# A change to a kernel

A Trainium2 kernel in raw Bass. Each change is traced through the code before it is run; then its result is given, and at the end why.

## The inputs

From the reference program:

~~~python
kernel_name = 'mk_gnn_preln_d4_gnn_r32_ca0c15'
~~~

The reference program's inputs, by name, type and shape:

~~~text
x: float32 [3125, 256]
src: int32 [53125]
dst: int32 [53125]
edge_attr_64: float32 [53125, 64]
L0_gnn_Wp1: float32 [256, 256]
L0_gnn_bp1: float32 [256]
L0_gnn_Wm1: float32 [256, 512]
L0_gnn_bm1: float32 [256]
L0_gnn_Wm2: float32 [256, 512]
L0_gnn_bm2: float32 [256]
L0_gnn_Wm3: float32 [256, 512]
L0_gnn_bm3: float32 [256]
L0_gnn_ln2_g: float32 [256]
L0_gnn_ln2_b: float32 [256]
L0_gnn_ln3_g: float32 [256]
L0_gnn_ln3_b: float32 [256]
L1_gnn_W_dis: float32 [16, 256]
L2_gnn_W1: float32 [256, 256]
L2_gnn_b1: float32 [256]
L2_gnn_W2: float32 [256, 256]
L2_gnn_b2: float32 [256]
L3_gnn_W1: float32 [320, 256]
L3_gnn_b1: float32 [256]
L3_gnn_W2: float32 [256, 256]
L3_gnn_b2: float32 [256]
L3_gnn_Wg: float32 [320, 256]
L3_gnn_bg: float32 [256]
L3_gnn_gamma: float32 [256]
L3_gnn_beta: float32 [256]
~~~

## The kernel

This version passes the check below. Parts that the changes do not touch are left out, as marked.

~~~python
import concourse.bass as bass
from concourse import mybir
from contextlib import ExitStack
N_NODES, N_EDGES, D, D_EDGE, D_Q = 3125, 53125, 256, 64, 16
P = 128
TILES = (N_NODES + P - 1) // P
ROWS = TILES * P
STEPS = 416
EDGES = P * STEPS
# ... lines 10 to 15 stand in the diff
BIG = 3.0e38
EPS = 1e-5
W_TAB = [D, D, D, D + D_Q, D, 2 * D]
W_STATE = [D, D, D, D + 2, D, D]
MAX, WSUM, SUM, MLP = "max", "weighted sum", "sum", "gated mlp"
KIND = [MAX, MAX, MAX, WSUM, SUM, MLP]
(M_PROJ, M_A_H, M_A_P, M_B_H, M_B_P, M_C_H, M_C_P, M_Q, M_S_H, M_S_P, M_EDGE) = range(11)
POOLED = (M_A_P, M_B_P, M_C_P, M_S_P)
BY_DVE = POOLED + (M_S_H,)
WGT_AT = {M_PROJ: 0, M_A_H: 2, M_A_P: 4, M_B_H: 6, M_B_P: 8, M_C_H: 10, M_C_P: 12, M_S_H: 14, M_S_P: 16}
BIASES = {M_PROJ: [0], M_A_H: [1], M_B_H: [2], M_C_H: [3], M_S_H: [4, 5], M_EDGE: [6, 7]}
B_CORE = 8
STAGE_W = {M_Q: D_Q, M_EDGE: 2 * D}
def build(nc, dram, out):
    f32, i32, bf16, f32r = mybir.dt.float32, mybir.dt.int32, mybir.dt.bfloat16, mybir.dt.float32r
    ALU, ACT, AX = mybir.AluOpType, mybir.ActivationFunctionType, mybir.AxisListType
    ds = bass.ds
    ctx = ExitStack()
    with ctx:
        def sb(name, shape, dt=f32):
            return ctx.enter_context(nc.sbuf_tensor(name, shape, dt))
        def sem(name):
            return ctx.enter_context(nc.semaphore(name))
        X = sb("X", [P, TILES * D])
        H = sb("H", [P, TILES * D])
        PG_W = STEPS * D_Q
        PG = sb("PG", [P, PG_W])
# ... lines 43 to 45 left out
        wgt = sb("wgt", [P, 18, D])
# ... lines 47 to 51 left out
        bias = sb("bias", [P, 9 * D], f32r)
# ... lines 53 to 56 left out
        iota_lo = sb("iota_lo", [P, P], bf16)
        iota_hi = sb("iota_hi", [P, TILES], bf16)
        zeros = sb("zeros", [P, D + 2])
        aT = sb("aT", [P, 2, 2, P])
        idx = sb("idx", [P, IDX_RING * G], i32)
# ... lines 62 to 70 left out
        rstd = sb("rstd", [P, TILES])
        nmr = sb("nmr", [P, TILES])
# ... lines 73 to 78 left out
        icnt = sb("icnt", [P, TILES])
# ... lines 80 to 96 left out
        after = RING * G * D + TILES * D
        tri = arena[:, after:after + P]
        dst_lo = arena[:, after + P:after + P + STEPS // 2].bitcast(bf16)
        dst_hi = arena[:, after + P + STEPS // 2:after + P + STEPS].bitcast(bf16)
# ... lines 101 to 109 left out
        raw_bias = state[:, 0:9, 0:D]
# ... lines 111 to 113 left out
        tp = [ctx.enter_context(nc.psum_tensor(f"tp{i}", [P, 512], f32)) for i in range(2)]
        mm_pair = ctx.enter_context(nc.psum_tensor("mm_pair", [P, 1024], f32))
        mm = [mm_pair[:, 0:512], mm_pair[:, 512:1024]]
        core = [ctx.enter_context(nc.psum_tensor(f"core{i}", [P, 512], f32)) for i in range(2)]
# ... lines 118 to 124 stand in the diff
        prep_step = sem("prep_step")
        idx_in = [sem(f"idx_in{i}") for i in range(IDX_RING)]
        rows_in = [sem(f"rows_in{i}") for i in range(RING)]
        state_done = sem("state_done")
# ... lines 129 to 139 left out
        tp_ready, at_ready, mm_ready, mm_used = (sem(n) for n in ("tp_ready", "at_ready", "mm_ready", "mm_used"))
        out_act, out_dve = sem("out_act"), sem("out_dve")
        stats_done = sem("stats_done")
        node_step = sem("node_step")
        var_ready, sd_ready, norm_ready = sem("var_ready"), sem("sd_ready"), sem("norm_ready")
        h_norm = sem("h_norm")
        tab_out = [sem(f"tab_out{i}") for i in range(5)]
        tab5_out = [sem(f"tab5_out{i}") for i in range(4)]
        bias_set, wattr_set, w2_in = sem("bias_set"), sem("wattr_set"), sem("w2_in")
        h_sum, h_scaled, x_sum = sem("h_sum"), sem("h_scaled"), sem("x_sum")
        mix_total, mix_inv, mix_share, mix_pooled = (sem(f"mix_{n}") for n in ("total", "inv", "share", "pooled"))
        relu_done = sem("relu_done")
# ... lines 152 to 157 left out
        pace = sem("pace")
        y_out = sem("y_out")
        block = ctx.enter_context(nc.Block())
# ... lines 161 to 166 stand in the diff
        def wait_paced(eng, s, v):
            wait(eng, s, v)
            if not isinstance(v, int):
                eng.sem_inc(pace)
        def tiles(eng, body, peel=1):
            for k in range(4 * peel):
                body(k, k % 4)
            with eng.Fori(peel, TILES // 4) as r:
                for i in range(4):
                    body(r * 4 + i, i)
            body(TILES - 1, 0)
        def groups(eng, body, unroll):
            for g in range(unroll):
                body(g, g)
            with eng.Fori(1, GROUPS // unroll) as r:
                for i in range(unroll):
                    body(r * unroll + i, i)
# ... lines 184 to 186 left out
        def earlier(g, slot, h, lag):
            d = (h - lag) // 2
            return g * 2 + (h - lag), g + d, (slot + d) % RING, (h - lag) % 2
        def used_rows(ps, g):
            return (msg_done, g * (G // 2)) if KIND[ps] == MLP else (state_done, ps * STEPS + g * G)
        def state_rows(ps):
            t = dram["states_wide"] if W_STATE[ps] > D else dram["states"]
            return t
        @block.sync
        def _(sp):
            for c in range(5):
# ... lines 198 to 205 stand in the diff
            for at, name in ((2, "w_l0a"), (6, "w_l0b"), (10, "w_l0c"), (14, "w_sage")):
                sp.dma_start(wgt[:, at:at + 4, :], dram[name]).then_inc(w_in, 16)
            for t, name in ((wq[:, :, :], "w_q"), (wedge[:, :, :], "w_edge")):
                sp.dma_start(t, dram[name]).then_inc(w_in, 16)
            for i in range(6):
                sp.dma_start(lnw[:, i, :], dram["ln"][i:i + 1, :].to_broadcast([P, D])).then_inc(w_in, 16)
            wait(sp, consts, 1)
            sp.dma_start(dram["states"][EDGES:EDGES + 1, :], zeros[0:1, 0:D]).then_inc(zero_out, 16)
            sp.dma_start(dram["states_wide"][EDGES:EDGES + 1, :], zeros[0:1, :]).then_inc(zero_out, 16)
            for i in range(2 * D_Q):
# ... lines 216 to 246 stand in the diff
                        load_attr(g, g)
                lag = 2 if KIND[ps] == MLP else 0
                def body(g, slot):
                    if lag and not (isinstance(g, int) and g + 2 > GROUPS):
                        wait(sp, attr_done, g + 1)
                        load_attr(g + 2, slot % 2)
                    if not isinstance(g, int) or g >= lag:
                        dump(g - lag, (slot - lag) % RING)
                        if not isinstance(g, int) or g - lag + IDX_RING < GROUPS:
                            wait(sp, *used_rows(ps, g - lag + 1))
# ... lines 257 to 276 stand in the diff
            sp.dma_start(dram["table3"].rearrange("(k p) w -> p k w", p=P)[:, :, D:D + D_Q], q_tiles).then_inc(tab_out[3], 16)
# ... lines 278 to 304 stand in the diff
            pool.memset(ones_sq[:, :], 1.0).then_inc(consts, 1)
            pool.memset(ident[:, :], 0.0).then_inc(consts, 1)
            pool.memset(tri, 1.0).then_inc(consts, 1)
            pool.memset(eps_t[:, :], EPS).then_inc(consts, 1)
            pool.memset(carryT[:, :, :], 0.0).then_inc(consts, 1)
            pool.iota(iota_lo[:, :], [[1, P]], base=0, channel_multiplier=0,
                      allow_small_or_imprecise_dtypes=True).then_inc(consts, 1)
            pool.iota(iota_hi[:, :], [[1, TILES]], base=0, channel_multiplier=0,
# ... lines 313 to 317 left out
            pool.memset(bias[:, :].bitcast(f32), 0.0).then_inc(consts, 1)
            pool.memset(bias_rows[:, :].bitcast(f32), 0.0).then_inc(consts, 1)
            pool.wait_ge(consts, 12)
            pool.affine_select(out=ident[:, :], in_=ident[:, :], compare_op=ALU.not_equal, fill=1.0,
                               base=0, pattern=[[-1, P]], channel_multiplier=1).then_inc(consts, 1)
            pool.affine_select(out=tri, in_=tri, compare_op=ALU.is_ge, fill=0.0,
# ... lines 324 to 330 stand in the diff
                else:
                    pool.wait_ge(tab_out[ps], 16 * count)
                per = GROUPS // IDX_RING
                def body(g, slot):
                    base = (ps * per + 1) * 16
                    wait_paced(pool, idx_in[slot], base if isinstance(g, int) else (g // IDX_RING) * 16 + base)
                    if not (isinstance(g, int) and g < RING):
                        wait_paced(pool, *used_rows(ps, g - (RING - 1)))
                    rs = slot % RING
                    for i in range(G):
                        pool.indirect_dma_start(RINGS[KIND[ps]][:, rs * G + i, 0:w], None, dram[f"table{ps}"],
                                                bass.IndirectOffsetOnAxis(idx[:, slot * G + i:slot * G + i + 1], 0)
                                                ).then_inc(rows_in[rs], 16)
                groups(pool, body, IDX_RING)
            def finish_pass(ps):
# ... lines 346 to 358 left out
                for k in range(TILES):
                    i, r = k % 4, k // 4
                    before = 16 * (ps * OF_SLOT[i] + r)
                    if before:
                        pool.wait_ge(pooled_in[i], before)
                    pool.indirect_dma_start(PG[:, k * w:k * w + w], None, t,
                                            bass.IndirectOffsetOnAxis(end_i[:, k:k + 1], 0)).then_inc(pooled_in[i], 16)
            for ps in range(6):
                if ps == 3:
                    for k in range(TILES):
# ... lines 369 to 375 stand in the diff
                    def add_beta(k, slot):
                        wait_paced(pool, h_norm, 5 * TILES + k + 1)
                        x = col(X, k, D)
                        pool.tensor_tensor(x, x, lnw[:, 5, :], ALU.add).then_inc(beta_added, 1)
                    tiles(pool, add_beta)
# ... lines 381 to 383 left out
        def _(pe):
            def stage(m, ready):
                w, base = STAGE_W.get(m, D), m * TILES
                used, used_base = consumer(m)
                src = PG if m in POOLED else H
                def transposes(k, slot):
                    ready(k, slot)
                    wait(pe, at_ready, base + max(k - 1, 0))
                    for c in range(2):
                        last = nc.tensor.transpose(tp[slot % 2][:, c * P:(c + 1) * P],
                                                   src[:, k * D + c * P:k * D + c * P + P], ident[:, :])
                    last.then_inc(tp_ready, 1)
                def multiply(k, slot):
                    wait(pe, at_ready, base + k + 1)
                    if k == 0 and m > 0:
                        before, before_base = consumer(m - 1)
                        wait(pe, before, before_base + TILES)
                    wait(pe, used, used_base + max(k - 1, 0))
                    o = mm[slot % 2][:, 0:w]
                    rows = BIASES.get(m, [])
                    for c in range(2):
                        rhs = wq[:, c, :] if m == M_Q else wedge[:, c, :] if m == M_EDGE else wgt[:, WGT_AT[m] + c, :]
                        last = nc.tensor.matmul(o, aT[:, slot % 2, c, :], rhs, start=(c == 0), stop=(c == 1 and not rows))
                    if m == M_EDGE:
                        last = nc.tensor.matmul(o, bias_rows[:, :], bias[:, rows[0] * D:(rows[-1] + 1) * D], start=False, stop=True)
                    else:
                        for n, b in enumerate(rows):
                            last = nc.tensor.matmul(o, bias_rows[:, :], bias[:, b * D:(b + 1) * D], start=False,
                                                    stop=(n == len(rows) - 1))
                    last.then_inc(mm_ready, 1)
                for k in range(TILES):
                    transposes(k, k % 4)
                    if k:
                        multiply(k - 1, (k - 1) % 4)
                multiply(TILES - 1, 0)
            def nothing(k, slot):
                pass
            def pooled(ps):
                def ready(k, slot):
                    n = OF_SLOT[slot]
                    wait(pe, pooled_in[slot], (k // 4) * 16 + 16 * (ps * n + 1))
                return ready
            def counts():
                o = tailU[:, 0:TILES]
                nc.tensor.matmul(o, ones_sq[:, :], zeros[:, 0:TILES], start=True, stop=False)
                def body(g, slot):
                    wait(pe, hot_done, g * G + G)
                    for i in range(G):
                        row = hot[:, slot * G + i, :]
                        last = nc.tensor.matmul(o, row[:, 0:P], row[:, P:P + TILES], start=False, stop=False)
                    last.then_inc(hot_used, 1)
# ... lines 435 to 442 left out
            def tail(ps):
                w = W_STATE[ps]
                pe.wait_ge(state_done, STEPS * (ps + 1))
# ... lines 446 to 455 left out
            def edge_mlp():
                pe.wait_ge(out_act, EDGE_BASE + TILES)
                pe.wait_ge(w2_in, 16)
                def attr_part(u, g, slot, h):
# ... lines 460 to 462 left out
                    for i in range(2):
                        rows = attr_split[:, slot % 2, (2 * h + i) * P:(2 * h + i + 1) * P]
# ... lines 465 to 484 left out
                def body(g, slot):
                    for h in range(2):
                        attr_part(g * 2 + h, g, slot, h)
                        for lag, part in ((1, hidden_T), (2, core_part)):
                            u, _, s, hh = earlier(g, slot, h, lag)
                            if not isinstance(u, int) or u >= 0:
                                part(u, s, hh)
                groups(pe, body, RING)
                hidden_T(PAIRS - 1, RING - 1, 1)
                core_part(PAIRS - 2, RING - 1, 0)
                core_part(PAIRS - 1, RING - 1, 1)
            pe.wait_ge(consts, 14)
            pe.wait_ge(bias_set, 4)
            stage(M_PROJ, lambda k, slot: wait(pe, h_norm, k + 1))
            pe.wait_ge(w_in, 16 * 12)
            stage(M_A_H, nothing)
            counts()
            tail(0)
            stage(M_A_P, pooled(0))
            stage(M_B_H, lambda k, slot: wait(pe, relu_done, k + 1))
            tail(1)
            stage(M_B_P, pooled(1))
            stage(M_C_H, lambda k, slot: wait(pe, out_dve, k + 1))
            tail(2)
            stage(M_C_P, pooled(2))
            stage(M_Q, lambda k, slot: wait(pe, h_norm, 3 * TILES + k + 1))
            tail(3)
            stage(M_S_H, lambda k, slot: wait(pe, h_norm, 4 * TILES + k + 1))
            tail(4)
            stage(M_S_P, pooled(4))
            stage(M_EDGE, lambda k, slot: wait(pe, h_norm, 5 * TILES + k + 1))
            pe.wait_ge(wattr_set, 2)
            edge_mlp()
# ... lines 518 to 524 stand in the diff
                    if isinstance(k, int):
                        wait(act, mm_ready, base + max(k - 1, 0))
                    else:
# ... lines 528 to 538 stand in the diff
                act.wait_ge(var_ready, n)
# ... lines 540 to 550 stand in the diff
                    nc.scalar.activation(col(dst, k, D), mm[slot % 2][:, 0:D], func).then_inc(out_act, 1)
                return output
            def relu_y(k, slot):
                wait(act, mm_used, consumer(M_A_P)[1] + k + 1)
                nc.scalar.activation(col(H, k, D), col(Y, k, D), ACT.Relu).then_inc(relu_done, 1)
            def weigh_rows():
                def body(g, slot):
                    wait(act, dot_done, g + 1)
                    wait(act, state_done, 3 * STEPS + (g - (RING - 1)) * G if not isinstance(g, int) else (3 * STEPS + (g - (RING - 1)) * G if g >= RING else 0))
                    for i in range(G):
                        s = slot * G + i
                        last = nc.scalar.activation(weighted[:, s, 0:D], ring_wide[:, s, 0:D], ACT.Copy,
                                                    scale=weighted[:, s, D:D + 1])
                        last.then_inc(wrow_done, 1)
                groups(act, body, RING)
            def edge_gates():
# ... lines 567 to 574 left out
                def hidden(u, slot, h):
                    wait(act, hT_ready, u + 1)
                    wait(act, core_ready, u - 1)
                    nc.scalar.activation(hidT[:, h, :], tp[h][:, :], ACT.Relu).then_inc(hT_done, 1)
                attr_high(0, 0)
                def body(g, slot):
                    for h in range(2):
                        u, _, s, hh = earlier(g, slot, h, 1)
                        if not isinstance(u, int) or u >= 0:
                            gate(u, s, hh)
                            hidden(u, s, hh)
                        if h == 0:
                            attr_high(g + 1, slot + 1)
# ... lines 588 to 599 stand in the diff
            stage(M_B_P, None)
            root(2)
            normalise(2, ACT.Identity, H, H)
            stage(M_C_H, product_to(M_C_H, Y, ACT.Copy))
            stage(M_C_P, None)
# ... lines 605 to 628 stand in the diff
        @block.vector
        def _(dve):
            v = nc.vector
# ... lines 632 to 636 left out
            at = {"base": 0, "n": 0}
            def chained(ins, wait=wait):
                at["n"] += 1
                ins.then_inc(node_step, 1)
                wait(dve, node_step, at["base"] + at["n"])
# ... lines 642 to 644 left out
            def moments(src, w, k):
                v.bn_stats(col(stat, k, 6), col(src, k, w, D)).then_inc(stats_done, 1)
            def pipeline(*parts):
                def body(k, slot, first=0):
                    for j, (part, done, base) in enumerate(parts):
                        if j < first or (isinstance(k, int) and k < j):
                            continue
                        if j:
                            wait(dve, parts[j - 1][1], parts[j - 1][2] + k - j + 1)
                        part(k - j, (slot - j) % 4).then_inc(done, 1)
                tiles(dve, body, peel=1 if len(parts) < 5 else 2)
                for j in range(1, len(parts)):
                    body(TILES - 1 + j, j % 4, first=j)
            def moments_of(src, w):
                return (lambda k, slot: v.bn_stats(col(stat, k, 6), col(src, k, w, D))), stats_done, 0
            norms = [0]
            def invert():
                norms[0] += 1
                dve.wait_ge(stats_done, TILES * norms[0])
                s3 = stat[:, :].rearrange("p (k c) -> p k c", c=6)
                mean_e, dev_e, mean_o, dev_o = (s3[:, :, c] for c in (1, 2, 4, 5))
                v.tensor_tensor(mv[:, 0, :], mean_e, mean_o, ALU.add).then_inc(node_step, 1)
                v.tensor_tensor(mv[:, 1, :], dev_e, dev_o, ALU.add).then_inc(node_step, 1)
                at["base"] += 2
                chained_once(v.tensor_tensor(sd[:, :], mean_e, mean_o, ALU.subtract))
                chained_once(v.tensor_tensor(sd[:, :], sd[:, :], sd[:, :], ALU.mult))
                chained_once(v.tensor_scalar(sd[:, :], sd[:, :], 0.25, None, ALU.mult))
                chained_once(v.scalar_tensor_tensor(out=mv[:, 1, :], in0=mv[:, 1, :], scalar=1.0 / D, in1=sd[:, :],
                                                    op0=ALU.mult, op1=ALU.add))
                v.engine_nop().then_inc(var_ready, 1)
                dve.wait_ge(sd_ready, norms[0])
                chained_once(v.reciprocal(rstd[:, :], sd[:, :]))
# ... lines 677 to 696 stand in the diff
            v.tensor_tensor(lo3, raw_wattr, hi3.bitcast(f32), ALU.subtract).then_inc(wattr_set, 1)
            dve.wait_ge(dst_in, 16)
            prep(v.memset(keep_sum[:, 0:1], 0.0))
            prep(v.tensor_tensor(keep_sum[:, 1:], dsti[:, 1:], dsti[:, 0:STEPS - 1], ALU.is_equal))
            v.tensor_scalar(keep_max[:, :], keep_sum[:, :], -1.0, BIG, ALU.add, ALU.mult).then_inc(masks_done, 1)
# ... lines 702 to 716 left out
            prep(v.scalar_tensor_tensor(out=tmp[:, 0, 0:1], in0=pcol[:, 3:4], scalar=-1.0, in1=pcol[:, 0:1],
                                        op0=ALU.add, op1=ALU.add))
            prep(v.tensor_copy(head_i[:, :], tmp[:, 0, 0:1]))
            prep(v.scalar_tensor_tensor(out=tmp[:, 1, 0:1], in0=pcol[:, 3:4], scalar=float(STEPS), in1=cont_sum[:, :],
                                        op0=ALU.is_equal, op1=ALU.mult))
            v.tensor_scalar(chain_sum[:, :], ident[:, :], tmp[:, 1, 0:1], None, ALU.mult).then_inc(chain_rhs, 1)
            def scan_step(ps, t, slot, t_mask, src):
                w = W_STATE[ps]
                if isinstance(t, int) and t == 0:
                    v.tensor_copy(state[:, slot, 0:w], src).then_inc(state_done, 1)
                    return
# ... lines 728 to 753 stand in the diff
                    rows_there(ps, g, slot)
                    if not (isinstance(g, int) and g < RING):
                        wait(dve, state_done, ps * STEPS + (g - RING + 1) * G)
                    n = g * 3
                    rs = slice(slot * G, slot * G + G)
                    qd = PG[:, g * G * D_Q:(g + 1) * G * D_Q] if isinstance(g, int) else PG[:, ds(g * (G * D_Q), G * D_Q)]
                    v.tensor_tensor(qprod, ring_wide[:, rs, D:D + D_Q], qd.rearrange("p (t w) -> p t w", w=D_Q),
                                    ALU.mult).then_inc(dot_step, 1)
                    wait(dve, dot_step, n + 1)
                    v.tensor_reduce(edot, qprod, AX.X, ALU.add).then_inc(dot_step, 1)
                    wait(dve, dot_step, n + 2)
                    v.tensor_scalar(weighted[:, rs, D + 1], edot, -1.0, 0.0, ALU.mult, ALU.max).then_inc(dot_step, 1)
                    wait(dve, dot_step, n + 3)
                    v.tensor_scalar(weighted[:, rs, D], edot, 0.0, None, ALU.max).then_inc(dot_done, 1)
# ... lines 768 to 772 left out
                def body(g, slot):
                    dots(g, slot)
                    if not (isinstance(g, int) and g == 0):
                        scans(g - 1, (slot - 1) % RING)
                groups(dve, body, RING)
                scans(GROUPS - 1, RING - 1)
            def mlp_pass():
                ps = 5
                dve.wait_ge(out_act, EDGE_BASE + TILES)
# ... lines 782 to 785 left out
                def add(u, g, slot, h):
# ... lines 787 to 790 left out
                    v.tensor_tensor(z, mm_pair[:, :].rearrange("p (s w) -> p s w", w=2 * D), z, ALU.add).then_inc(z_done, 1)
                def message(u, g, slot, h):
# ... lines 793 to 795 left out
                    v.tensor_tensor(msg[:, h, :].rearrange("p (s w) -> p s w", w=D), core[h][:, :].rearrange("p (s w) -> p s w", w=D),
                                    ring_mlp[:, s:s + 2, D:2 * D], ALU.mult).then_inc(msg_done, 1)
# ... lines 798 to 816 left out
                def body(g, slot):
                    for h in range(2):
                        turn(g, slot, h)
                    attr_low(g + 1, slot + 1)
# ... lines 821 to 825 left out
            def tail(ps):
                w = W_STATE[ps]
                wide = w > D
                row = chain_max if KIND[ps] == MAX else chain_sum
# ... lines 830 to 845 left out
            def pooled(ps, k, slot):
                n = OF_SLOT[slot]
                wait(dve, pooled_in[slot], (k // 4) * 16 + 16 * (ps * n + 1))
# ... lines 849 to 855 left out
            total, within = tmp[:, 2, 0:TILES], tmp[:, 3, 0:TILES]
# ... lines 857 to 880 left out
            def sum_halves(m):
                def add(k, slot):
# ... lines 883 to 888 left out
            def first(k, slot):
                product(M_A_P, k)
                y = col(Y, k, D)
                v.tensor_tensor(y, mm[slot % 2][:, 0:D], y, ALU.add).then_inc(mm_used, 1)
# ... lines 893 to 895 left out
            dve.wait_ge(w_in, 16 * 12)
            pipeline(sum_halves(M_B_P), (relu_and_add, h_sum, 0), moments_of(H, D))
            invert()
            def times_weight(row, n):
                def mult(k, slot):
                    wait(dve, h_norm, n * TILES + k + 1)
# ... lines 902 to 915 left out
            pipeline((times_weight(2, 2), h_scaled, TILES), (x_plus_h, x_sum, TILES), moments_of(X, D))
            invert()
            qe = PG[:, :].rearrange("p (t w) -> p t w", w=D_Q)
# ... lines 919 to 921 left out
            for c in range(D_Q):
                prep(v.tensor_tensor_scan(qe[:, :, c], keep_sum[:, :], qe[:, :, c], 0.0, ALU.mult, ALU.add))
            weighted_pass()
# ... lines 925 to 962 stand in the diff
            mlp_pass()
            tail(5)
            def last_sum(k, slot):
                pooled(5, k, slot)
                return v.tensor_tensor(col(H, k, D), col(PG, k, D), col(H, k, D), ALU.add)
            pipeline((last_sum, h_sum, 2 * TILES), moments_of(H, D))
            invert()
            dve.wait_ge(beta_added, TILES)
            pipeline((times_weight(4, 6), h_scaled, 2 * TILES), (x_plus_h, out_dve, TILES))
def kernel(x, src, dst, edge_attr_64, **w):
# ... lines 973 to 1003 left out
    dram = {n: nc.dram_tensor(f"in_{n}", a.shape, mybir.dt.from_np(a.dtype), kind="ExternalInput").ap()
# ... lines 1005 to 1008 left out
    for n, shape in scratch.items():
        dram[n] = nc.dram_tensor(n, shape, mybir.dt.float32, kind="Internal").ap()
# ... lines 1011 to 1014 left out
~~~

## The check

Each version is built for the chip and then run in the instruction-level simulator with its race detector on. The run must end, and the outputs must be finite and agree with the reference within bounds. A version can fail by a data race, a semaphore race, a deadlock, NaN or inf, wrong values, a read of memory that it has not written, or a refusal by the build. The simulator fills memory that was never written with NaN and refuses most reads of bytes that still belong to an earlier tile.

## Change 1, to the kernel above

~~~diff
--- before.py
+++ after.py
@@ -10,6 +10,7 @@
 G = 4
 GROUPS = STEPS // G
 PAIRS = STEPS // 2
+TAB_DMAS = -(-TILES // 4)
 OF_SLOT = [7, 6, 6, 6]
 RING = 4
 IDX_RING = 8
@@ -118,7 +119,7 @@
         tailT = ctx.enter_context(nc.psum_tensor("tailT", [P, 512], f32))
         tailU = ctx.enter_context(nc.psum_tensor("tailU", [P, 512], f32))
         x_in = [sem(f"x_in{i}") for i in range(5)]
-        small_in, dst_in, w_in = sem("small_in"), sem("dst_in"), sem("w_in")
+        bias_in, small_in, dst_in, w_in = sem("bias_in"), sem("small_in"), sem("dst_in"), sem("w_in")
         consts = sem("consts")
         zero_out = sem("zero_out")
         masks_done = sem("masks_done")
@@ -161,6 +162,8 @@
         def col(t, k, w, n=None):
             n = w if n is None else n
             return t[:, k * w:k * w + n] if isinstance(k, int) else t[:, ds(k * w, n)]
+        def tile_of(t, k):
+            return t[:, k:k + 1] if isinstance(k, int) else t[:, ds(k, 1)]
         def wait(eng, s, v):
             if not isinstance(v, int) or v > 0:
                 eng.wait_ge(s, v)
@@ -198,8 +201,6 @@
                 sp.dma_start(X[:, :].rearrange("p (k w) -> p k w", w=D)[:, 5 * c:5 * c + 5, :],
                              dram["x"].rearrange("(k p) w -> p k w", p=P)[:, 5 * c:5 * c + 5, :]).then_inc(x_in[c], 16)
             sp.dma_start(dst_prev[:, :], dram["dst"]).then_inc(dst_in, 16)
-            for row in (0, 32):
-                sp.dma_start(raw_bias[row:row + 1, :, :], dram["bias"]).then_inc(small_in, 16)
             for row in (0, D_EDGE):
                 sp.dma_start(raw_wattr[row:row + D_EDGE, :, :], dram["w_attr"]).then_inc(small_in, 16)
             sp.dma_start(wgt[:, 0:2, :], dram["w_proj"]).then_inc(small_in, 16)
@@ -216,31 +217,31 @@
                 half = STEPS // 2 * D_Q // D_Q
                 sp.dma_start(dram["q_edge"][0:EDGES, :].rearrange("(p t) w -> p (t w)", t=STEPS)[:, i * half:(i + 1) * half],
                              zeros[:, 0:half]).then_inc(zero_out, 16)
-            def table(ps, src, width, s, first, at=0):
-                def body(k, slot):
-                    wait(sp, s, first + k + 1)
-                    rows = dram[f"table{ps}"][k * P:(k + 1) * P, at:at + width] if isinstance(k, int) \
-                        else dram[f"table{ps}"][ds(k * P, P), at:at + width]
-                    sp.dma_start(rows, col(src, k, width)).then_inc(tab_out[ps], 16)
-                tiles(sp, body)
+            def table(ps, src, s, first):
+                for k in range(0, TILES, 4):
+                    n = min(4, TILES - k)
+                    wait(sp, s, first + k + n)
+                    sp.dma_start(dram[f"table{ps}"][k * P:(k + n) * P, 0:D].rearrange("(k p) w -> p k w", p=P),
+                                 src[:, k * D:(k + n) * D].rearrange("p (k w) -> p k w", w=D)).then_inc(tab_out[ps], 16)
+            idx_per = GROUPS // IDX_RING
+            def load_idx(g, slot):
+                piece = dram["src"][g] if isinstance(g, int) else dram["src"][ds(g, 1)].rearrange("a p k -> (a p) k")
+                sp.dma_start(idx[:, slot * G:slot * G + G], piece).then_inc(idx_in[slot], 16)
+            def first_indices():
+                for g in range(IDX_RING):
+                    load_idx(g, g)
             def spool(ps):
                 w = W_STATE[ps]
                 rows = state_rows(ps)[0:EDGES, :].rearrange("(p t) w -> p (t w)", t=STEPS)
-                per = GROUPS // IDX_RING
                 def dump(g, slot):
                     wait(sp, state_done, ps * STEPS + g * G + G)
                     piece = rows[:, g * G * w:(g + 1) * G * w] if isinstance(g, int) else rows[:, ds(g * (G * w), G * w)]
                     sp.dma_start(piece.rearrange("p (t w) -> p t w", w=w),
                                  state[:, slot * G:slot * G + G, 0:w]).then_inc(dumped[slot], 16)
-                def load_idx(g, slot):
-                    piece = dram["src"][g] if isinstance(g, int) else dram["src"][ds(g, 1)].rearrange("a p k -> (a p) k")
-                    sp.dma_start(idx[:, slot * G:slot * G + G], piece).then_inc(idx_in[slot], 16)
                 def load_attr(g, slot):
                     piece = dram["attr"][g] if isinstance(g, int) else dram["attr"][ds(g, 1)].rearrange("a p k -> (a p) k")
                     for row in (0, D_EDGE):
                         sp.dma_start(attr_raw[row:row + D_EDGE, slot, :], piece).then_inc(attr_in[slot], 16)
-                for g in range(IDX_RING):
-                    load_idx(g, g)
                 if KIND[ps] == MLP:
                     sp.dma_start(w2, dram["w_2"]).then_inc(w2_in, 16)
                     for g in range(2):
@@ -257,20 +258,24 @@
                             load_idx(g - lag + IDX_RING, (slot - lag) % IDX_RING)
                 for g in range(IDX_RING):
                     body(g, g)
-                with sp.Fori(1, per - 1) as r:
+                with sp.Fori(1, idx_per - 1) as r:
                     for i in range(IDX_RING):
                         body(r * IDX_RING + i, i)
                 for g in range(GROUPS - IDX_RING, GROUPS):
                     body(g, g % IDX_RING)
                 for g in range(GROUPS - lag, GROUPS):
                     dump(g, g % RING)
-            table(0, PG, D, out_act, 0)
+            first_indices()
+            table(0, PG, out_act, 0)
             spool(0)
-            table(1, H, D, relu_done, 0)
+            first_indices()
+            table(1, H, relu_done, 0)
             spool(1)
-            table(2, H, D, out_dve, 0)
+            first_indices()
+            table(2, H, out_dve, 0)
             spool(2)
-            table(3, H, D, h_norm, 3 * TILES)
+            first_indices()
+            table(3, H, h_norm, 3 * TILES)
             wait(sp, out_act, Q_BASE + TILES)
             q_tiles = Q[:, :].rearrange("p (k w) -> p k w", w=D_Q)
             sp.dma_start(dram["q_node"].rearrange("(k p) w -> p k w", p=P), q_tiles).then_inc(tab_out[3], 16)
@@ -278,27 +283,24 @@
             wait(sp, qslot_out, 16 * TILES)
             sp.dma_start(PG[:, :], dram["q_edge"][0:EDGES, :].rearrange("(p t) w -> p (t w)", t=STEPS)).then_inc(qedge_in, 16)
             spool(3)
-            table(4, H, D, h_norm, 4 * TILES)
+            first_indices()
+            table(4, H, h_norm, 4 * TILES)
             spool(4)
+            first_indices()
             def edge_table(k, slot):
                 wait(sp, out_act, EDGE_BASE + k + 1)
                 rows = dram["table5"][k * P:(k + 1) * P, :] if isinstance(k, int) else dram["table5"][ds(k * P, P), :]
                 sp.dma_start(rows, ring_mlp[:, slot, :]).then_inc(tab5_out[slot], 16)
             tiles(sp, edge_table)
             spool(5)
-            def result(k, slot):
-                wait(sp, out_dve, TILES + k + 1)
-                rows = out[k * P:(k + 1) * P, :] if isinstance(k, int) else out[ds(k * P, P), :]
-                sp.dma_start(rows, col(X, k, D)).then_inc(y_out, 16)
-            for k in range(4):
-                result(k, k)
-            with sp.Fori(1, TILES // 4) as r:
-                for i in range(4):
-                    result(r * 4 + i, i)
+            for k in range(0, TILES - 1, 4):
+                wait(sp, out_dve, TILES + k + 4)
+                sp.dma_start(out[k * P:(k + 4) * P, :].rearrange("(k p) w -> p k w", p=P),
+                             X[:, k * D:(k + 4) * D].rearrange("p (k w) -> p k w", w=D)).then_inc(y_out, 16)
             last_rows = N_NODES - (TILES - 1) * P
             wait(sp, out_dve, 2 * TILES)
             sp.dma_start(out[(TILES - 1) * P:N_NODES, :], X[0:last_rows, (TILES - 1) * D:]).then_inc(y_out, 16)
-            sp.wait_ge(y_out, 16 * TILES)
+            sp.wait_ge(y_out, 16 * TAB_DMAS)
         @block.gpsimd
         def _(pool):
             pool.memset(zeros[:, :], 0.0).then_inc(consts, 1)
@@ -324,7 +326,7 @@
                                base=0, pattern=[[1, P]], channel_multiplier=-1).then_inc(consts, 1)
             def run_pass(ps):
                 w = W_TAB[ps]
-                count = TILES + (2 if ps == 3 else 0)
+                count = TAB_DMAS + (2 if ps == 3 else 0)
                 if ps == 5:
                     for slot, s in enumerate(tab5_out):
                         pool.wait_ge(s, 16 * OF_SLOT[slot])
@@ -369,7 +371,7 @@
                         pool.wait_ge(out_act, Q_BASE + k + 1)
                         pool.indirect_dma_start(dram["q_edge"], bass.IndirectOffsetOnAxis(start_i[:, k:k + 1], 0),
                                                 Q[:, k * D_Q:(k + 1) * D_Q], None).then_inc(qslot_out, 16)
-                    pool.wait_ge(tab_out[3], 16 * (TILES + 2))
+                    pool.wait_ge(tab_out[3], 16 * (TAB_DMAS + 2))
                     pool.indirect_dma_start(qhead[:, :], None, dram["q_node"],
                                             bass.IndirectOffsetOnAxis(dst_prev[:, 1:2], 0)).then_inc(qhead_in, 16)
                 if ps == 5:
@@ -518,7 +520,10 @@
             tail(5)
         @block.scalar
         def _(act):
-            def stage(m, output):
+            def normalised(func, src, dst, k):
+                nc.scalar.activation(col(dst, k, D), col(src, k, D), func, bias=tile_of(nmr, k),
+                                     scale=tile_of(rstd, k)).then_inc(h_norm, 1)
+            def stage(m, output, norm=None):
                 base = m * TILES
                 def copy_T(k, slot):
                     wait(act, tp_ready, base + k + 1)
@@ -528,11 +533,19 @@
                         wait(act, mm_ready, base + k - 1)
                     nc.scalar.activation(aT[:, slot % 2, :, :], tp[slot % 2][:, 0:2 * P].rearrange("p (c n) -> p c n", n=P),
                                          ACT.Copy).then_inc(at_ready, 1)
+                lag = 2 if norm else 0
+                if norm:
+                    act.wait_ge(norm_ready, norm[0])
                 def body(k, slot):
-                    copy_T(k, slot)
-                    if output and not (isinstance(k, int) and k == 0):
-                        output(k - 1, (slot - 1) % 4)
+                    if norm and not (isinstance(k, int) and k >= TILES):
+                        normalised(norm[1], norm[2], H, k)
+                    if not isinstance(k, int) or k >= lag:
+                        copy_T(k - lag, (slot - lag) % 4)
+                    if output and (not isinstance(k, int) or k > lag):
+                        output(k - lag - 1, (slot - lag - 1) % 4)
                 tiles(act, body)
+                for k in range(TILES, TILES + lag):
+                    body(k, k % 4)
                 if output:
                     output(TILES - 1, 0)
             def root(n):
@@ -540,11 +553,7 @@
                 nc.scalar.activation(sd[:, :], mv[:, 1, :], ACT.Sqrt, bias=eps_t[:, 0:1]).then_inc(sd_ready, 1)
             def normalise(n, func, src, dst):
                 act.wait_ge(norm_ready, n)
-                def body(k, slot):
-                    rs = rstd[:, k:k + 1] if isinstance(k, int) else rstd[:, ds(k, 1)]
-                    nm = nmr[:, k:k + 1] if isinstance(k, int) else nmr[:, ds(k, 1)]
-                    nc.scalar.activation(col(dst, k, D), col(src, k, D), func, bias=nm, scale=rs).then_inc(h_norm, 1)
-                tiles(act, body)
+                tiles(act, lambda k, slot: normalised(func, src, dst, k))
             def product_to(m, dst, func):
                 def output(k, slot):
                     wait(act, mm_ready, m * TILES + k + 1)
@@ -588,12 +597,13 @@
                 groups(act, body, RING)
                 gate(PAIRS - 1, RING - 1, 1)
                 hidden(PAIRS - 1, RING - 1, 1)
+            for row in (0, 32):
+                act.dma_start(raw_bias[row:row + 1, :, :], dram["bias"]).then_inc(bias_in, 16)
             act.wait_ge(consts, 14)
             for row in (0, 32):
                 nc.scalar.activation(bias_rows[row:row + 1, :], ones_sq[row:row + 1, :], ACT.Copy).then_inc(bias_set, 1)
             root(1)
-            normalise(1, ACT.Relu, X, H)
-            stage(M_PROJ, product_to(M_PROJ, PG, ACT.Relu))
+            stage(M_PROJ, product_to(M_PROJ, PG, ACT.Relu), (1, ACT.Relu, X))
             stage(M_A_H, product_to(M_A_H, Y, ACT.Copy))
             stage(M_A_P, relu_y)
             stage(M_B_H, product_to(M_B_H, Y, ACT.Copy))
@@ -605,24 +615,22 @@
             root(3)
             normalise(3, ACT.Identity, H, H)
             root(4)
-            normalise(4, ACT.Relu, X, H)
             def scaled_q(k, slot):
                 wait(act, mm_ready, M_Q * TILES + k + 1)
                 nc.scalar.activation(col(Q, k, D_Q), mm[slot % 2][:, 0:D_Q], ACT.Copy, scale=0.25).then_inc(out_act, 1)
-            stage(M_Q, scaled_q)
+            stage(M_Q, scaled_q, (4, ACT.Relu, X))
             weigh_rows()
             root(5)
             normalise(5, ACT.Relu, X, H)
             stage(M_S_H, None)
             stage(M_S_P, None)
             root(6)
-            normalise(6, ACT.Relu, X, H)
             def staged(k, slot):
                 wait(act, mm_ready, M_EDGE * TILES + k + 1)
                 if not (isinstance(k, int) and k < 4):
                     wait(act, tab5_out[slot], (k // 4) * 16)
                 nc.scalar.activation(ring_mlp[:, slot, :], mm[slot % 2][:, :], ACT.Copy).then_inc(out_act, 1)
-            stage(M_EDGE, staged)
+            stage(M_EDGE, staged, (6, ACT.Relu, X))
             edge_gates()
             root(7)
             normalise(7, ACT.Identity, H, H)
@@ -677,20 +685,19 @@
                 v.scalar_tensor_tensor(out=nmr[:, :], in0=mv[:, 0, :], scalar=-0.5, in1=rstd[:, :],
                                        op0=ALU.mult, op1=ALU.mult).then_inc(norm_ready, 1)
                 dve.wait_ge(norm_ready, norms[0])
-            def per_tile(t, k):
-                return t[:, k:k + 1] if isinstance(k, int) else t[:, ds(k, 1)]
-            for c in range(TILES // 5):
-                dve.wait_ge(x_in[c], 16)
-                with dve.Fori(5 * c, 5 * c + 5) as k:
-                    moments(X, D, k)
-            invert()
             dve.wait_ge(consts, 14)
-            dve.wait_ge(small_in, 16 * 5)
+            dve.wait_ge(bias_in, 16 * 2)
             b3 = bias[:, :].rearrange("p (b w) -> p b w", w=D)
             v.tensor_copy(b3[0:1, :, :], raw_bias[0:1, :, :]).then_inc(bias_set, 1)
             prep(v.tensor_copy(b3[32:33, :, :], raw_bias[32:33, :, :]))
             v.tensor_tensor(b3[32:33, :, :], raw_bias[32:33, :, :], b3[32:33, :, :].bitcast(f32),
                             ALU.subtract).then_inc(bias_set, 1)
+            for k in range(TILES):
+                if k % 5 == 0:
+                    dve.wait_ge(x_in[k // 5], 16)
+                moments(X, D, k)
+            invert()
+            dve.wait_ge(small_in, 16 * 3)
             hi3, lo3 = (t[:, :].rearrange("p (b w) -> p b w", w=D) for t in (wattr_hi, wattr_lo))
             v.tensor_copy(hi3, raw_wattr).then_inc(wattr_set, 1)
             dve.wait_ge(wattr_set, 1)
@@ -728,26 +735,37 @@
                 wait(dve, state_done, ps * STEPS + t)
                 mask, op0, op1 = (keep_max, ALU.add, ALU.max) if KIND[ps] == MAX else (keep_sum, ALU.mult, ALU.add)
                 v.scalar_tensor_tensor(out=state[:, slot, 0:w], in0=state[:, (slot - 1) % (RING * G), 0:w],
-                                       scalar=per_tile(mask, t_mask), in1=src, op0=op0, op1=op1).then_inc(state_done, 1)
+                                       scalar=tile_of(mask, t_mask), in1=src, op0=op0, op1=op1).then_inc(state_done, 1)
             def slot_free(ps, g, slot):
                 wait(dve, dumped[slot], (ps * (GROUPS // RING) + g // RING) * 16)
             def rows_there(ps, g, slot):
                 wait(dve, rows_in[slot], (ps * (GROUPS // RING) + g // RING + 1) * (16 * G))
-            def scan_pass(ps):
+            def scan_pass(ps, beside=None):
                 w = W_STATE[ps]
                 def body(g, slot):
                     if ps == 0:
                         wait(dve, hot_used, g - (RING - 1) if not isinstance(g, int) else max(g - (RING - 1), 0))
                         for i in range(G):
                             row = hot[:, slot * G + i, :]
-                            v.tensor_scalar(row[:, 0:P], iota_lo[:, :], per_tile(dst_lo, g * G + i), None, ALU.is_equal)
-                            v.tensor_scalar(row[:, P:P + TILES], iota_hi[:, :], per_tile(dst_hi, g * G + i), None,
+                            v.tensor_scalar(row[:, 0:P], iota_lo[:, :], tile_of(dst_lo, g * G + i), None, ALU.is_equal)
+                            v.tensor_scalar(row[:, P:P + TILES], iota_hi[:, :], tile_of(dst_hi, g * G + i), None,
                                             ALU.is_equal).then_inc(hot_done, 1)
                     rows_there(ps, g, slot)
                     slot_free(ps, g, slot)
                     for i in range(G):
                         scan_step(ps, g * G + i, slot * G + i, g * G + i, RINGS[KIND[ps]][:, slot * G + i, 0:w])
-                groups(dve, body, RING)
+                if not beside:
+                    groups(dve, body, RING)
+                    return
+                def both(g, slot):
+                    body(g, slot)
+                    beside(g, slot)
+                tiles(dve, both)
+                for g in range(TILES, TILES + 3):
+                    body(g, g % RING)
+                with dve.Fori(TILES // RING + 1, GROUPS // RING) as r:
+                    for i in range(RING):
+                        body(r * RING + i, i)
             def weighted_pass():
                 ps = 3
                 def dots(g, slot):
@@ -925,38 +943,52 @@
             tail(3)
             w = W_STATE[3]
             inv, rr = tmp[:, 5, 0:TILES], tmp[:, 6, 0:TILES]
-            def pg_row(k):
-                return col(PG, k, w)
-            def total(k, slot):
-                pooled(3, k, slot)
-                row = pg_row(k)
-                return v.scalar_tensor_tensor(out=per_tile(inv, k), in0=row[:, D:D + 1], scalar=0.01, in1=row[:, D + 1:D + 2],
-                                              op0=ALU.add, op1=ALU.add)
-            def invert_total(k, slot):
-                if not isinstance(k, int):
-                    dve.sem_inc(pace)
-                return v.reciprocal(per_tile(inv, k), per_tile(inv, k))
-            def own_share(k, slot):
-                return v.tensor_tensor(per_tile(rr, k), pg_row(k)[:, D + 1:D + 2], per_tile(inv, k), ALU.mult)
-            def add_pooled(k, slot):
-                return v.scalar_tensor_tensor(out=col(X, k, D), in0=pg_row(k)[:, 0:D], scalar=per_tile(inv, k),
-                                              in1=col(X, k, D), op0=ALU.mult, op1=ALU.add)
-            def add_own(k, slot):
-                return v.scalar_tensor_tensor(out=col(X, k, D), in0=col(H, k, D), scalar=per_tile(rr, k),
-                                              in1=col(X, k, D), op0=ALU.mult, op1=ALU.add)
-            pipeline((total, mix_total, 0), (invert_total, mix_inv, 0), (own_share, mix_share, 0),
-                     (add_pooled, mix_pooled, 0), (add_own, x_sum, 2 * TILES), moments_of(X, D))
+            def sums(g, n, at):
+                return col(PG, g, 4 * w, n * w).rearrange("p (k w) -> p k w", w=w)[:, :, at:at + 1]
+            def four(t, g, n):
+                return col(t, g, 4, n).rearrange("p (k w) -> p k w", w=1)
+            def mix(g, n, before):
+                old = [(g - 1) * 4 + i for i in range(before)]
+                if n:
+                    for i in range(n):
+                        pooled(3, g * 4 + i, i)
+                    v.scalar_tensor_tensor(out=four(inv, g, n), in0=sums(g, n, D), scalar=0.01, in1=sums(g, n, D + 1),
+                                           op0=ALU.add, op1=ALU.add).then_inc(mix_total, 1)
+                for k in old:
+                    wait(dve, mix_inv, g)
+                    v.scalar_tensor_tensor(out=col(X, k, D), in0=col(PG, k, w, D), scalar=tile_of(inv, k),
+                                           in1=col(X, k, D), op0=ALU.mult, op1=ALU.add).then_inc(mix_pooled, 1)
+                if n:
+                    wait(dve, mix_total, g + 1)
+                    if not isinstance(g, int):
+                        dve.sem_inc(pace)
+                    v.reciprocal(four(inv, g, n), four(inv, g, n)).then_inc(mix_inv, 1)
+                for k in old:
+                    wait(dve, mix_pooled, k + 1)
+                    wait(dve, mix_share, g)
+                    v.scalar_tensor_tensor(out=col(X, k, D), in0=col(H, k, D), scalar=tile_of(rr, k),
+                                           in1=col(X, k, D), op0=ALU.mult, op1=ALU.add).then_inc(x_sum, 1)
+                if n:
+                    wait(dve, mix_inv, g + 1)
+                    v.tensor_tensor(four(rr, g, n), sums(g, n, D + 1), four(inv, g, n), ALU.mult).then_inc(mix_share, 1)
+                for k in old:
+                    wait(dve, x_sum, 2 * TILES + k + 1)
+                    moments(X, D, k)
+            mix(0, 4, 0)
+            with dve.Fori(1, TILES // 4) as g:
+                mix(g, 4, 4)
+            mix(TILES // 4, 1, 4)
+            mix(TILES // 4 + 1, 0, 1)
             invert()
             def own_half(k, slot):
                 product(M_S_H, k)
                 wait(dve, h_norm, 4 * TILES + k + 1)
                 v.tensor_tensor(col(X, k, D), mm[slot % 2][:, 0:D], col(X, k, D), ALU.add).then_inc(mm_used, 1)
-            tiles(dve, own_half)
-            scan_pass(4)
+            scan_pass(4, own_half)
             tail(4)
             def sage(k, slot):
                 product(M_S_P, k)
-                return v.scalar_tensor_tensor(out=col(X, k, D), in0=mm[slot % 2][:, 0:D], scalar=per_tile(icnt, k),
+                return v.scalar_tensor_tensor(out=col(X, k, D), in0=mm[slot % 2][:, 0:D], scalar=tile_of(icnt, k),
                                               in1=col(X, k, D), op0=ALU.mult, op1=ALU.add)
             pipeline((sage, mm_used, consumer(M_S_P)[1]), moments_of(X, D))
             invert()
~~~

### Trace

1. Inventory in diff order.
- `TAB_DMAS = -(-TILES // 4)`, which is 7 for TILES = 25.
- New semaphore `bias_in`; new helper `tile_of`.
- SP drops the two `raw_bias` loads that counted on `small_in`.
- `table` stores four tiles per DMA. `first_indices` moves ahead of each table, touching `idx` and `idx_in`.
- The `out` stores become six grouped DMAs plus a last one, and `y_out` expects 16*7.
- Pool waits on `tab_out` with TAB_DMAS.
- ACT `stage` gains a normalising prefix with lag 2 for M_PROJ, M_Q and M_EDGE (X, H, `h_norm`, `aT`).
- ACT issues the `raw_bias` DMAs on `bias_in`.
- DVE prepares the bias first, then the moments and `invert`, then waits `small_in` 48.
- `scan_pass(4, own_half)` interleaves products with scans (`mm_used`, X).
- The weighted mix is rewritten over groups of four (`inv`, `rr`, `mix_*`, `x_sum`, `stat`).

2. Table counts. `range(0, TILES, 4)` gives k = 0, 4, ..., 24. At k=0, n=4 and the wait is first+4. At k=12 it is first+16. At k=24, n=1 and the wait is first+25. That makes seven DMAs and 112 increments. Pool waits 16*7, and for pass 3 16*9 with the `q_node` and `table3` stores. The two sides agree. Each view has matching dims [128, n, 256].

3. Result stores. k = 0..20 gives six DMAs waiting TILES+4 ... TILES+24. The partial last tile makes seven, so `y_out` reaches 112 = 16*TAB_DMAS. Rows 0..3071 and then 3072..3124 cover all 3125.

4. `first_indices` early: can it overwrite an index column still being read by a gather? `spool(ps)` ends with `dump`, whose final wait is `state_done` at ps*416+416. The last scan needed `rows_in` for the last group, so every gather of that pass had completed. The overwrite is therefore ordered. `idx_in[slot]` gets 13 loads per pass in either placement, and Pool's `base` of (ps*13+1)*16 still fits.

5. ACT pipeline with lag 2. At k=0 and 1 only `normalised` runs. At k=2 comes `copy_T(0, 0)`, and at k=3 `copy_T(1, 1)` and `output(0, 0)`. In a middle trip, k=12 gives `copy_T(10, 2)` and `output(9, 1)`. At k=24, slot 0 gives `copy_T(22, 2)` and `output(21, 1)`. Then 25 and 26 finish copies 23 and 24 and outputs 22 and 23, and `output(24, 0)` closes. PE's transpose k waits `h_norm` k+1 and `at_ready` k-1, both issued earlier by ACT, so there is no cycle. The bias and scale operands are [P,1] columns, legal for ACTIVATE.

6. Split of `small_in`. What remains on it: two `raw_wattr` loads plus `sp.dma_start(wgt[:, 0:2, :], dram["w_proj"]).then_inc(small_in, 16)`. Three DMAs make 48, and DVE's `dve.wait_ge(small_in, 16 * 3)` matches. `bias_in` gets 2*16 = 32, and DVE waits 32. The numbers are right, but the semaphore also carried an order for another engine, so the position of the wait matters.

7. Who reads `wgt[:, 0:2, :]`? PE in M_PROJ, with `WGT_AT[M_PROJ]` = 0: `rhs = ... wgt[:, WGT_AT[m] + c, :]`. PE's waits before it are `pe.wait_ge(consts, 14)`, `pe.wait_ge(bias_set, 4)`, `h_norm` k+1, `at_ready` k+1 and, from k = 2 on, `out_act` k-1. PE's wait on `w_in` comes after the stage and counts other loads. There is no `small_in` wait on PE. Could order arrive transitively?

8. Before the change, DVE ran `dve.wait_ge(small_in, 16 * 5)` and only then incremented `bias_set` twice. `bias_set` >= 4 needs both DVE increments, since ACT supplies only two. PE reaching 4 therefore implied that `w_proj` had landed.

9. After the change, DVE's two `bias_set` increments follow only `consts` 14 and `bias_in` 32. `small_in` is waited for after `invert()`. Follow tile 0: `x_in[0..4]` lead to 25 `stats_done`, then `var_ready` 1. ACT's `root(1)` gives `sd_ready`, DVE gives `norm_ready` 1, ACT gives `h_norm` 1, PE transposes, and ACT's `copy_T(0)` raises `at_ready` to 1. For k=0 and m=0 the previous-stage wait is skipped and the `used` wait has value `used_base + 0`, a count of consumers, not of the load. No link passes DVE's `small_in` wait, which stands behind `norm_ready` in DVE's stream.

10. Does SP issue order help? `w_proj` is issued after the x loads on the same queue. The Trainium skill (DMA: Bandwidth & Descriptors) states that completion is not FIFO per issuing engine and that only the full semaphore count shows the data has landed. `x_in[4]` >= 16 also concerns an earlier DMA, so even FIFO would say nothing of the later one. The matmul's read of `wgt[:, 0:2, :]` and the DMA's write are unordered. Some Pool lines before `consts` 14 are left out, but the printed ones show no wait on `small_in`.

11. Scan beside products. `tiles(dve, both)` covers g = 0..24. Next come 25, 26 and 27 with slots 1, 2 and 3, then Fori 7..103, so 104 groups are complete. `own_half(k)` waits M_S_H products. PE enters M_S_H after `tail(3)` and needs only ACT's normalise 5, so the scans' wait on table 4 closes no cycle.

12. Mix counts. In `mix(0,4,0)`, `mix_total`, `mix_inv` and `mix_share` each become 1. At g=3, tiles 8..11 wait `mix_inv` 3 and `mix_share` 3, and `x_sum` 2*25+k+1. At g=6, tiles 20..23 run beside n=1. At g=7, tile 24 waits `mix_inv` 7, and seven increments exist. Each same-engine read of a fresh result has its semaphore wait. Bias preparation ahead of the moments uses `raw_bias` in `state`, finished before any scan.

13. Weighing. The groupings, lags and counts hold. The fault met first is the M_PROJ weight read: no chain joins the `w_proj` DMA's completion to PE. If timing lets the weights land first the numbers may be right, but a race detector working from ordering would still flag it. An unlanded load would read unwritten bytes, which is the less likely first report. The forecast is a data race on `wgt`.

Verdict before the run: it fails with a data race (chance of passing: 5 in 100).

### Result

The version failed with a data race.

~~~text
RaceCondition: Single-core race (core 0)
READ(wgt) without proper synchronization with prior op WRITE(wgt) that updates small_in to 48, but this READ only waited on small_in >= 0. The prior op is SDMA packets on HWDGE queue of SP (qSPDynamicHW) engines 0,1,2,3,4,5,6,7,8,9,10,11,12,13,14,15 (#8 on engine 0).
Prior Instruction I-60 :  SP DMACopy out=[dt.float32@wgt_set:[[4608, 128], [1, 512]]] in=[dt.float32@in_w_proj_set:[[512, 128], [1, 512]]] queue=qSPDynamicHW mode=Copy oob_is_err=True cce_op=AluOpType.bypass single_packet=False ant_dge_precooked=True  update:S[small_in]+=16
Current Instruction I-4717 :  PE Matmult wait:S[at_ready]>=1 out=[dt.float32@mm_pair_set:[[1024, 128], [1, 256]]] in=[dt.float32@wgt_set:[[4608, 128], [1, 256]], dt.float32@aT_set:[[512, 128], [1, 128]]] start_tensor_calc=True stop_tensor_calc=False tile_size=(128, 128) tile_position=(0, 0) 
~~~

## Trying a fix

Steps 7 to 9 found this fault. I-60 is the `w_proj` load into `wgt[:, 0:2, :]`, raising `small_in` to 48; I-4717 is an M_PROJ matmul on PE, ordered behind `small_in` only to 0. PE, the reader, needs its own wait for all three loads.

~~~diff
--- before.py
+++ after.py
@@ -498,4 +498,5 @@
             pe.wait_ge(consts, 14)
             pe.wait_ge(bias_set, 4)
+            pe.wait_ge(small_in, 16 * 3)
             stage(M_PROJ, lambda k, slot: wait(pe, h_norm, k + 1))
             pe.wait_ge(w_in, 16 * 12)
~~~

Three DMAs raise `small_in`, so 48 is reached only when `w_proj` has landed, and every M_PROJ matmul follows the wait. None of the loads waits for PE, so no cycle forms, and DVE keeps its late wait, so the bias and moments order stays. The remaining risk is a second fault that this early race hid, in the grouped mix or the scans beside `own_half`; their counts agree. Chance of passing: 85 in 100.

The patched version passed the check.

The run confirms that with the wait added the version passes; it was not run on a chip. The patch cures the fault. It orders slightly more than the matmuls need: all of M_PROJ, its transposes included, also stands behind the two `w_attr` loads, because they share `small_in`. A semaphore for `w_proj` alone would avoid that. No part of the change is taken back. The try's "needs its own wait for all three loads" is too strict: the matmuls need only `w_proj`, and a `small_in` wait on DVE ahead of its last `bias_set` increment would order them too, since PE waits for `bias_set` 4.

## Why change 1 failed

A read of what a DMA fills needs an order behind that DMA, such as the reader's own wait for its full count or a semaphore raised after such a wait. The DMA page of the Trainium skill says that only the full count shows landed data. Before the change, DVE's early wait for all five loads stood ahead of its `bias_set` increments and protected PE. A chip could multiply by whatever bytes `wgt` held before the load landed (not run).

The trace in hindsight. The forecast was right. Steps 6 to 10 decided it, by asking which other engine had been ordered through DVE's old `small_in` wait.

Step 11 has two false statements. "Fori 7..103" should be r from 7 to 25, since `GROUPS // RING` is 26; with four groups each, that covers groups 28 to 103, and the total of 104 stands. "needs only ACT's normalise 5" is false: M_S_H on PE also waits `at_ready` from ACT's `stage(M_S_H, None)` and its consumer's count, which DVE's `own_half` raises.

The patched version passed, which settles the doubts about a cycle and the mix for this check. Step 10 could not rule out a `small_in` wait in the left-out Pool lines; the message, which gives `small_in >= 0` for the matmul, shows that no such order reached PE.

To carry over. When a wait in one engine's stream is moved later, in whole or in part, list the semaphore increments that stand between its old place and its new one, and check whether another engine relied on one of them for the order that the wait gave.
